# A change to a kernel

A Trainium2 kernel in raw Bass. Each change is traced through the code before it is run; then its result is given, and at the end why.

## The inputs

The reference program's inputs, by name, type and shape:

~~~text
x: float32 [32, 64, 128]
ctx_1024: float32 [32, 64, 128]
L0_xattn_W_Q: float32 [16, 128, 8]
L0_xattn_W_K: float32 [16, 128, 8]
L0_xattn_W_V: float32 [16, 128, 8]
L0_xattn_g_w: float32 [128, 128]
L0_xattn_g_b: float32 [128]
L0_xattn_out_w: float32 [128, 128]
L0_xattn_out_b: float32 [128]
L0_ffn_Wg: float32 [128, 8]
L0_ffn_bg: float32 [8]
L0_ffn_W1: float32 [8, 128, 512]
L0_ffn_b1: float32 [8, 512]
L0_ffn_W2: float32 [8, 512, 128]
L0_ffn_b2: float32 [8, 128]
~~~

## The kernel

This version passes the check below. Parts that the changes do not touch are left out, as marked.

~~~python
from contextlib import ExitStack
import numpy as np
import concourse.bass as bass
# ... lines 4 to 9 stand in the diff
AX = mybir.AxisListType
P = 128
BATCH, SEQ, D = 32, 64, 128
HEADS, HD = 16, 8
TOKENS = BATCH * SEQ
TILES = TOKENS // P
UNIT = 2 * P
UNITS = TOKENS // UNIT
UB = UNIT // SEQ
GROUPS = 4
GH = HEADS // GROUPS
Q = 32
QUARTER = TOKENS // 4
QT = TILES // 4
EXPERTS, HIDDEN = 8, 512
HC = HIDDEN // P
SLOT_TILES = TILES + EXPERTS - 1
ROW = 2 * D + 1
EPS = 1e-5
# ... lines 29 to 37 stand in the diff
    _at += _width
CONST_WIDTH = _at
EARLY_CONSTS = CONST_AT["head_mean"][0]
ATTN_WEIGHTS = ["q", "q_pair_swapped", "k", "k_pair_swapped", "v_transposed", "gate", "out"]
def build(nc, x, ctx, w_attn, g_b, out_b, w_gate, b_gate, w1, b1, w2, b2, consts, out):
    stack = ExitStack()
    with stack:
        def sb(name, shape, dt=F32):
            return stack.enter_context(nc.sbuf_tensor(name, shape, dt))
        def bank(name):
            return stack.enter_context(nc.psum_tensor(name, [P, 512], F32))
        def sem(name):
# ... lines 50 to 52 left out
        wat = sb("wat", [P, len(ATTN_WEIGHTS), P])
        w_v = sb("w_v", [P, P])
        warm = sb("warm", [P, 512], BF16)
# ... lines 56 to 62 stand in the diff
        b1_all = sb("b1_all", [P, EXPERTS * HC])
        b2_all = sb("b2_all", [P, EXPERTS * D])
        x_all = sb("x_all", [P, TILES, D])
        x_plus_b = sb("x_plus_b", [P, TILES, D])
# ... lines 67 to 70 left out
        xn = [sb(f"xn{r}", [P, 2, D]) for r in range(2)]
# ... lines 72 to 74 left out
        k_parts = sb("k_parts", [P, 2, UNIT])
        q_sum = [sb(f"q_sum{r}", [P, UNIT]) for r in range(2)]
        k_sum = [sb(f"k_sum{r}", [P, UNIT]) for r in range(2)]
        q_heads = [sb(f"q_heads{r}", [P, UB, GH, SEQ]) for r in range(2)]
        k_groups = [sb(f"k_groups{r}", [P, GROUPS, UNIT]) for r in range(2)]
        v_batches = [sb(f"v_batches{r}", [P, 2, 2, P]) for r in range(2)]
        sim = [sb(f"sim{j}", [P, 2, 512]) for j in range(2)]
        ret_sum = [sb(f"ret_sum{j}", [P, GH - 1, P]) for j in range(2)]
        retT = sb("retT", [P, TOKENS])
# ... lines 84 to 92 stand in the diff
        mean_var2 = sb("mean_var2", [P, TILES, 2])
# ... lines 94 to 113 stand in the diff
        end_tile = sb("end_tile", [P, EXPERTS])
        base = sb("base", [P, EXPERTS])
        counts_before = sb("counts_before", [P, EXPERTS, TILES])
        place = sb("place", te)
        place_b = sb("place_b", te)
        place_chosen = sb("place_chosen", te)
        slot = sb("slot", [P, TILES])
        slot_i = sb("slot_i", [P, TILES], I32)
        slot_parts_i = sb("slot_parts_i", [P, 2, TILES], I32)
        slot_parts = sb("slot_parts", [P, 2, TILES])
# ... lines 124 to 135 stand in the diff
        w1_now = [sb(f"w1_now{r}", [P, HIDDEN]) for r in range(2)]
        hiddenT = [sb(f"hiddenT{r}", [P, HC, P]) for r in range(2)]
        y_bias = [sb(f"y_bias{r}", [P, D]) for r in range(2)]
        bank_t, bank_q, bank_k, bank_gv = (bank(f"bank_{n}") for n in ("t", "q", "k", "gv"))
        bank_s = [bank(f"bank_s{i}") for i in range(2)]
        bank_o = [bank(f"bank_o{i}") for i in range(2)]
        def const(name, *dims):
            at, width = CONST_AT[name]
            part = cst[:, at:at + width]
            if dims:
                part = part.rearrange("p (a b) -> p a b", a=dims[0])
            return part
        consts_in, late_consts_in, attn_w_in, bias_in, expert_w_in = map(
            sem, ("consts_in", "late_consts_in", "attn_w_in", "bias_in", "expert_w_in"))
        x_in = [sem(f"x_in{c}") for c in range(4)]
        ctx_ld = [sem(f"ctx_ld{r}") for r in range(2)]
        zeroed, warm_zeroed = map(sem, ("zeroed", "warm_zeroed"))
        xb_done = sem("xb_done")
        dve_step = sem("dve_step")
        var_done, std_done, rstd_done = map(sem, ("var_done", "std_done", "rstd_done"))
        wv_done, wv_copied = map(sem, ("wv_done", "wv_copied"))
        xn_done, xT_done, xcT_done = map(sem, ("xn_done", "xT_done", "xcT_done"))
        q_done, k_done, gv_done = map(sem, ("q_done", "k_done", "gv_done"))
        q_rotated, k_rotated, q_summed, k_summed = map(sem, ("q_rotated", "k_rotated", "q_summed", "k_summed"))
        qh_done, kg_done, gv_copied = map(sem, ("qh_done", "kg_done", "gv_copied"))
        scores_done, sim_done, av_done = map(sem, ("scores_done", "sim_done", "av_done"))
        head0_done, head_added, ret_done = map(sem, ("head0_done", "head_added", "ret_done"))
# ... lines 163 to 174 stand in the diff
        slotT_done, slotT_copied, w1_copied = map(sem, ("slotT_done", "slotT_copied", "w1_copied"))
        hidden_done, silu_done, y_done, y_biased, out_done = map(
            sem, ("hidden_done", "silu_done", "y_done", "y_biased", "out_done"))
# ... lines 178 to 182 left out
        def _(sp):
            x_tiles = x.rearrange("(t p) d -> p t d", p=P)
            ctx_units = ctx.rearrange("(m j p) d -> m p j d", p=P, j=2)
            def load_ctx(m, r):
                sp.wait_ge(xT_done, START + m - 1)
                sp.dma_start(ctx_in[r][:, :, :],
# ... lines 189 to 191 left out
            for c in range(4):
                sp.dma_start(x_all[:, QT * c:QT * c + QT, :], x_tiles[:, QT * c:QT * c + QT, :]).then_inc(x_in[c], 16)
                if c == 0:
                    load_ctx(0, 0)
# ... lines 196 to 202 stand in the diff
                load_ctx(m, m % 2)
            sp.dma_start(w1_all[:, :], w1).then_inc(expert_w_in, 16)
            sp.dma_start(w2_all[:, :], w2).then_inc(expert_w_in, 16)
            sp.dma_start(b1_all[:, :], b1).then_inc(expert_w_in, 16)
            sp.dma_start(b2_all[:, :], b2.partition_broadcast(P)).then_inc(expert_w_in, 16)
            row_tiles = token_rows.rearrange("(t p) r -> p t r", p=P)
            for c in range(4):
                sp.wait_ge(xn2_done, c + 1)
                sp.dma_start(row_tiles[:, QT * c:QT * c + QT, 0:2 * D], rows[:, QT * c:QT * c + QT, :]
                             ).then_inc(rows_out, 16)
            sp.wait_ge(weight_done, 1)
            with nc.allow_non_contiguous_dma(reason="one weight per token"):
                sp.dma_start(row_tiles[:, :, 2 * D:ROW], top_weight[:, :].unsqueeze(2)).then_inc(weights_out, 16)
        @block.gpsimd
        def _(pool):
# ... lines 218 to 222 left out
            def add_k(m, r):
                pool.wait_ge(k_rotated, m + 1)
                pool.wait_ge(kg_done, START + m - 1)
                pool.tensor_tensor(k_sum[r][:, :], k_parts[:, 0, :], k_parts[:, 1, :], ALU.add).then_inc(k_summed, 1)
            add_k(0, 0)
            pool.wait_ge(bias_in, 64)
            for c in range(4):
                pool.wait_ge(x_in[c], 16)
                tiles = slice(QT * c, QT * c + QT)
                pool.tensor_tensor(x_plus_b[:, tiles, :], x_all[:, tiles, :],
                                   out_bias[:, :].unsqueeze(1).broadcast_to([P, QT, D]), ALU.add).then_inc(xb_done, 1)
                if c == 0:
                    add_k(1, 1)
            with pool.Fori(0, (UNITS - 2) // 2) as n:
                for r in range(2):
                    add_k(2 * n + 2 + r, r)
            for c in range(4):
                cols = slice(QUARTER * c, QUARTER * c + QUARTER)
# ... lines 241 to 246 stand in the diff
            pool.wait_ge(weights_out, 16)
            def gather(i):
# ... lines 249 to 251 left out
                pool.indirect_dma_start(out=got_rows[u][:, :], out_offset=None, in_=token_rows[:, :],
                                        in_offset=bass.IndirectOffsetOnAxis(ap=indices[:, 0, i:i + 1], axis=0),
# ... lines 254 to 259 stand in the diff
                                        bounds_check=last_row, oob_is_err=False).then_inc(scattered[i % RING], 16)
            AHEAD = RING - 2
            for i in range(AHEAD):
                gather(i)
            for i in range(SLOT_TILES):
                if i + AHEAD < SLOT_TILES:
                    gather(i + AHEAD)
                scatter(i)
            for u in range(RING):
                pool.wait_ge(scattered[u], 16 * len(range(u, SLOT_TILES, RING)))
        @block.scalar
        def _(act):
# ... lines 272 to 274 left out
            act.dma_start(gate_bias[:, :], g_b).then_inc(bias_in, 16)
            def roots(tiles, step):
                act.wait_ge(var_done, step)
                nc.scalar.activation(std[:, tiles], rstd[:, tiles], ACT.Sqrt).then_inc(std_done, 1)
            roots(slice(0, QT), 1)
            act.wait_ge(wv_done, 1)
            nc.scalar.activation(w_v[:, :], bank_gv[:, 0:P], ACT.Copy).then_inc(wv_copied, 1)
            head_mask = const("head_in_group")
            def copy_transposed(m, r):
                act.wait_ge(xT_done, START + m + 1)
                act.wait_ge(gv_done, START + m - 1)
                nc.scalar.activation(xcT[r][:, :], bank_t[:, :], ACT.Copy).then_inc(xcT_done, 1)
# ... lines 287 to 299 left out
            def gate_and_values(m, r):
                act.wait_ge(gv_done, START + m + 1)
                act.wait_ge(av_done, START + 2 * (m - 1))
                nc.scalar.activation(gateT[:, bass.ds(m * UNIT, UNIT)], bank_gv[:, 0:UNIT], ACT.Silu,
                                     bias=gate_bias[:, 0:1])
                values = bank_gv[:, UNIT:2 * UNIT].rearrange("p (j f) -> p j f", j=2)
                nc.scalar.activation(v_batches[r][0:64, :, 0, :], values[0:64], ACT.Copy)
                nc.scalar.activation(v_batches[r][64:128, :, 1, :], values[64:128], ACT.Copy).then_inc(gv_copied, 1)
            def first_head(m, j):
# ... lines 309 to 311 left out
                nc.scalar.activation(ret_sum[j][:, 0, :].rearrange("p (b i) -> p b i", b=2),
                                     bank_o[j][:, :].rearrange("p (b h i) -> p b h i", b=2, h=GH)[:, :, 0, :],
                                     ACT.Copy, scale=head_mask[:, 0:1]).then_inc(head0_done, 1)
# ... lines 315 to 324 left out
            act.wait_ge(bias_in, 64)
# ... lines 326 to 336 left out
            for c in range(4):
                cols = slice(QUARTER * c, QUARTER * c + QUARTER)
                act.wait_ge(ret_done, START + QT * (c + 1))
                act.wait_ge(xb_done, c + 1)
                nc.scalar.activation(squares[:, cols], retT[:, cols], ACT.Square).then_inc(squared, 1)
            act.wait_ge(hvar_eps, 1)
            nc.scalar.activation(head_std[:, :], head_var[:, :], ACT.Sqrt).then_inc(hstd_done, 1)
            def copy_xn2T(c):
# ... lines 345 to 359 stand in the diff
                e = act.value_load(tile_expert[0:1, bass.ds(i, 1)], min_val=0, max_val=EXPERTS - 1)
                act.wait_ge(hidden_done, START + i + 1)
                act.wait_ge(y_done, START + i - 1)
                h_bank = (bank_q, bank_k)[r]
                for c in range(HC):
                    last = nc.scalar.activation(hiddenT[r][:, c, :], h_bank[:, P * c:P * c + P], ACT.Silu,
                                                bias=b1_all[:, bass.ds(e * HC + c, 1)])
# ... lines 367 to 370 left out
        def _(dve):
            steps = [0]
            def chain(ins):
                steps[0] += 1
                ins.then_inc(dve_step, 1)
                dve.wait_ge(dve_step, steps[0])
            nc.vector.memset(warm[:, :], 0.0).then_inc(warm_zeroed, 1)
            def statistics(first, end):
                for t in range(first, end):
                    if t % QT == 0:
                        dve.wait_ge(x_in[t // QT], 16)
# ... lines 382 to 413 left out
            def rotate_qk(m, r):
                dve.wait_ge(q_done, m + 1)
                dve.wait_ge(q_summed, m)
                rotate(q_parts, bank_q, 0).then_inc(q_rotated, 1)
                dve.wait_ge(k_done, m + 1)
                dve.wait_ge(k_summed, m)
                rotate(k_parts, bank_k, 2).then_inc(k_rotated, 1)
# ... lines 421 to 424 left out
            def mask_scores(m, j):
                tile = 2 * m + j
                for gp in range(2):
# ... lines 428 to 430 left out
                    nc.vector.tensor_tensor(sim[j][:, gp, :].rearrange("p (h i) -> p h i", i=SEQ),
                                            bank_s[gp][:, :].rearrange("p (h i) -> p h i", i=SEQ),
                                            causal, ALU.mult).then_inc(sim_done, 1)
            def add_heads(m, j):
# ... lines 435 to 437 left out
                for h in range(1, GH):
                    if h > 1:
                        dve.wait_ge(head_added, 2 * tile + h - 1)
                    before = ret_sum[j][:, h - 1, :].rearrange("p (b i) -> p b i", b=2)
                    after = ret_sum[j][:, h, :] if h < GH - 1 else retT[:, bass.ds(tile * P, P)]
                    ins = nc.vector.scalar_tensor_tensor(
# ... lines 444 to 464 left out
            for g in range(GROUPS):
                last = nc.vector.tensor_copy(k_groups[0][Q * g:Q * g + Q, g, :], k_sum[0][Q * g:Q * g + Q, :])
            last.then_inc(kg_done, 1)
            with dve.Fori(0, (UNITS - 2) // 2) as n:
                for r in range(2):
                    unit(2 * n + r, r, more=2)
# ... lines 471 to 477 stand in the diff
                dve.wait_ge(spread_done, c + 1)
                dve.wait_ge(ret_gated, c + 1)
                if c >= 2:
                    dve.wait_ge(proj_done, c - 1)
                nc.vector.tensor_tensor(attn[c % 2][:, :], (bank_q, bank_k)[c % 2][:, :],
                                        ret_gate[:, QUARTER * c:QUARTER * c + QUARTER], ALU.mult
                                        ).then_inc(attn_done, 1)
            def residual(c):
                tiles = slice(QT * c, QT * c + QT)
                dve.wait_ge(proj_done, c + 1)
                dve.wait_ge(xb_done, c + 1)
                nc.vector.tensor_tensor(rows[:, tiles, D:2 * D],
                                        bank_o[c % 2][:, :].rearrange("p (t d) -> p t d", d=D),
                                        x_plus_b[:, tiles, :], ALU.add).then_inc(x1_done, 1)
                dve.wait_ge(x1_done, c + 1)
                for t in range(QT * c, QT * c + QT):
                    last = nc.vector.bn_stats(stats2[:, t, :], rows[:, t, D:2 * D])
                chain(last)
                for t in range(QT * c, QT * c + QT):
                    last = nc.vector.bn_aggr(mean_var2[:, t, :], stats2[:, t, :])
# ... lines 498 to 535 stand in the diff
            dve.wait_ge(powers_done, 1)
            chain(nc.vector.tensor_reduce(power_sum[:, :], powers[:, :, :], AX.X, ALU.add))
            nc.vector.reciprocal(top_weight[:, :], power_sum[:, :]).then_inc(weight_done, 1)
# ... lines 539 to 589 stand in the diff
                e = dve.value_load(tile_expert[0:1, bass.ds(i, 1)], min_val=0, max_val=EXPERTS - 1)
                dve.wait_ge(hidden_done, START + i - 1)
# ... lines 592 to 596 left out
            def finish(i, r, u):
# ... lines 598 to 602 left out
                nc.vector.scalar_tensor_tensor(out=got_rows[u][:, 0:D], in0=y_bias[r][:, :],
                                               scalar=got_rows[u][:, 2 * D:ROW], in1=got_rows[u][:, D:2 * D],
                                               op0=ALU.mult, op1=ALU.add).then_inc(out_done, 1)
# ... lines 606 to 614 left out
        def _(pe):
            mm = nc.tensor.matmul
            ident = const("ident")
            def keep_warm(n):
                for _ in range(n):
                    mm(bank_s[0][:, :], warm[:, 0:P], warm[:, :], start=True, stop=True)
# ... lines 621 to 624 left out
            mm(bank_gv[:, 0:P], wat[:, 4, :], const("centre"), start=True, stop=True).then_inc(wv_done, 1)
            def turn(m, r, round_):
# ... lines 627 to 629 left out
                for s, src in enumerate((xn[r], ctx_in[r])):
                    for j in range(2):
                        at = s * UNIT + j * P
# ... lines 633 to 649 left out
            def scores(m, r, j):
# ... lines 651 to 653 left out
                for gp in range(2):
                    pe.wait_ge(sim_done, START + 4 * m + 2 * j + gp - 1)
                    for b in range(2):
                        for gi in range(2):
                            at = j * P + b * SEQ
# ... lines 659 to 691 left out
            with pe.Fori(0, (UNITS - 2) // 2) as n:
                unit(2 * n, 0, n)
                unit(2 * n + 1, 1, n + 1)
            unit(UNITS - 2, 0, UNITS // 2 - 1)
            unit(UNITS - 1, 1, 0, more=False)
            pe.wait_ge(late_consts_in, 16)
# ... lines 698 to 711 stand in the diff
                    pe.wait_ge(x1_done, c - 1)
                for t in range(QT):
                    last = mm(bank_o[c % 2][:, P * t:P * t + P], attn[c % 2][:, P * t:P * t + P], wat[:, 6, :],
                              start=True, stop=True)
                last.then_inc(proj_done, 1)
            def turn_xn2(c):
                pe.wait_ge(xn2_done, c + 1)
                if c >= 2:
                    pe.wait_ge(xn2T_copied, c - 1)
                for t in range(QT):
                    last = nc.tensor.transpose(bank_s[c % 2][:, P * t:P * t + P], rows[:, QT * c + t, 0:D], ident)
# ... lines 723 to 730 stand in the diff
            spread(1)
            for c in range(4):
                project_out(c)
                if c + 2 < 4:
                    spread(c + 2)
# ... lines 736 to 739 left out
            turn_xn2(2)
            route(1)
# ... lines 742 to 760 stand in the diff
                pe.wait_ge(got[u], 16 * (round_ + 1))
                pe.wait_ge(slotT_copied, START + i - 1)
                nc.tensor.transpose(bank_s[r][:, 0:P], got_rows[u][:, 0:D], ident).then_inc(slotT_done, 1)
# ... lines 764 to 788 left out
def constants():
    f = np.float32
    p = np.arange(P)
    head, dim = p // HD, p % HD
# ... lines 793 to 796 left out
    scale = length_base.astype(np.float64)[None, :] ** power.astype(np.float64)
    half = HD // 2
    inv_freq = (1.0 / 10000.0 ** (np.arange(half, dtype=np.float64) / half)).astype(f)
    angle = (pos.astype(f)[:, None] * inv_freq[None, :]).astype(np.float64)
    sin, cos = np.sin(angle), np.cos(angle)
    gamma = 1.0 - np.exp(np.linspace(np.log(1.0 / 32.0), np.log(1.0 / 512.0), HEADS)).astype(f)
    gamma = gamma.astype(f).astype(np.float64)[head][:, None]
    sign = np.where(dim % 2 == 0, -1.0, 1.0)[:, None]
    pair = dim // 2
    up, down = gamma ** pos[None, :], gamma ** -pos[None, :].astype(np.float64)
# ... lines 807 to 815 stand in the diff
        "causal": (p % SEQ)[:, None] <= pos[None, :],
        "head_in_group": (head % GH)[:, None] == np.arange(GH)[None, :],
        "centre": np.eye(P) - (head[:, None] == head[None, :]) / HD,
        "head_mean": head_mean,
        "spread": spread,
# ... lines 821 to 831 stand in the diff
        at, width = CONST_AT[name]
        out[:, at:at + width] = full[name]
    return out
def kernel(x, ctx_1024, L0_xattn_W_Q, L0_xattn_W_K, L0_xattn_W_V, L0_xattn_g_w, L0_xattn_g_b, L0_xattn_out_w,
           L0_xattn_out_b, L0_ffn_Wg, L0_ffn_bg, L0_ffn_W1, L0_ffn_b1, L0_ffn_W2, L0_ffn_b2):
    import concourse.bacc as bacc
    from concourse.bass_utils import run_bass_kernel_spmd
    def per_head(w):
        return np.asarray(w).transpose(1, 0, 2).reshape(D, D)
    swap = np.arange(D) ^ 1
    w_q, w_k, w_v = per_head(L0_xattn_W_Q), per_head(L0_xattn_W_K), per_head(L0_xattn_W_V)
# ... lines 843 to 848 stand in the diff
        "w_attn": np.stack(stacked, axis=1),
# ... lines 850 to 856 stand in the diff
        "b2": np.asarray(L0_ffn_b2).reshape(EXPERTS * D),
        "consts": constants(),
# ... lines 859 to 868 left out
~~~

## The check

Each version is built for the chip and then run in the instruction-level simulator with its race detector on. The run must end, and the outputs must be finite and agree with the reference within bounds. A version can fail by a data race, a semaphore race, a deadlock, NaN or inf, wrong values, a read of memory that it has not written, or a refusal by the build. The simulator fills memory that was never written with NaN and refuses most reads of bytes that still belong to an earlier tile.

## Change 1, to the kernel above

~~~diff
--- before.py
+++ after.py
@@ -4,6 +4,7 @@
 from concourse import mybir
 F32 = mybir.dt.float32
 BF16 = mybir.dt.bfloat16
+F16 = mybir.dt.float16
 I32 = mybir.dt.int32
 ALU = mybir.AluOpType
 ACT = mybir.ActivationFunctionType
@@ -29,9 +30,9 @@
 RING = 12
 NO_TOKEN = 1 << 16
 CONST_PARTS = [("ident", P), ("rotary", 4 * SEQ), ("causal", SEQ), ("head_in_group", GH),
-               ("centre", P), ("head_mean", Q), ("spread", 4 * P), ("before", P), ("ones", P),
-               ("iota", P), ("tile_no", TILES), ("expert_rank", EXPERTS), ("tile_edge", TILES),
-               ("not_first_tile", EXPERTS * TILES), ("partition", 1)]
+               ("centre", P), ("head_mean", 2 * Q), ("spread", UNITS * P), ("before", P), ("ones", P),
+               ("iota", P), ("token_number", TILES), ("expert_rank", EXPERTS),
+               ("tile_edge", TILES), ("not_first_tile", EXPERTS * TILES)]
 CONST_AT, _at = {}, 0
 for _name, _width in CONST_PARTS:
     CONST_AT[_name] = (_at, _width)
@@ -56,7 +57,7 @@
         unused = sb("unused", [P, 4])
         gate_bias = sb("gate_bias", [P, 1])
         out_bias = sb("out_bias", [P, D])
-        router_bias = sb("router_bias", [P, EXPERTS])
+        router_bias = sb("router_bias", [P, 1])
         router_w = sb("router_w", [P, Q])
         w1_all = sb("w1_all", [P, EXPERTS * HIDDEN])
         w2_all = sb("w2_all", [P, EXPERTS * HC * D])
@@ -84,9 +85,9 @@
         gateT = sb("gateT", [P, TOKENS])
         ret_gate = sb("ret_gate", [P, TOKENS])
         squares = x_all[:, :, :].rearrange("p t d -> p (t d)")
-        head_var = sb("head_var", [P, 512])
-        head_std = sb("head_std", [P, 512])
-        head_rstd = sb("head_rstd", [P, 512])
+        head_var = sb("head_var", [P, UNIT])
+        head_std = sb("head_std", [P, UNIT])
+        head_rstd = sb("head_rstd", [P, UNIT])
         attn = [sb(f"attn{r}", [P, QUARTER]) for r in range(2)]
         rows = sb("rows", [P, TILES, 2 * D])
         stats2 = sb("stats2", [P, TILES, 6])
@@ -94,20 +95,18 @@
         var_eps2 = sb("var_eps2", [P, TILES])
         std2 = sb("std2", [P, TILES])
         rstd2 = sb("rstd2", [P, TILES])
+        shift2 = sb("shift2", [P, TILES])
         xn2T = retT
         logitsT = sb("logitsT", [P, 512])
         te = [P, TILES, EXPERTS]
-        logits = sb("logits", te)
         top = sb("top", [P, TILES])
         below_top = sb("below_top", te)
         powers = sb("powers", te)
         power_sum = sb("power_sum", [P, TILES])
         top_weight = sb("top_weight", [P, TILES])
-        is_top = sb("is_top", te)
         rank_of_top = sb("rank_of_top", te)
         best_rank = sb("best_rank", [P, TILES])
-        chosen = sb("chosen", te)
-        counts = sb("counts", [P, EXPERTS, TILES])
+        chosen = sb("chosen", te, BF16)
         counts_to = sb("counts_to", [P, EXPERTS, TILES])
         tiles_used = sb("tiles_used", [P, EXPERTS, TILES])
         n_tiles = sb("n_tiles", [P, EXPERTS])
@@ -124,12 +123,12 @@
         past_end = sb("past_end", [P, SLOT_TILES, EXPERTS])
         tile_expert_f = sb("tile_expert_f", [P, SLOT_TILES])
         tile_expert = sb("tile_expert", [P, SLOT_TILES], I32)
-        in_tile = sb("in_tile", [P, TILES, 3, SLOT_TILES], BF16)
-        in_lane = sb("in_lane", [P, TILES, P], BF16)
-        iota_b = sb("iota_b", [P, P], BF16)
-        inverse = sb("inverse", [P, 3, SLOT_TILES])
-        source = sb("source", [P, SLOT_TILES])
-        target = sb("target", [P, SLOT_TILES])
+        is_tile = sb("is_tile", [P, TILES, SLOT_TILES], F16)
+        in_tile = sb("in_tile", [P, TILES, SLOT_TILES], F16)
+        in_lane = sb("in_lane", [P, TILES, P], F16)
+        iota_h = sb("iota_h", [P, P], F16)
+        before_ones = sb("before_ones", [P, 2, P], BF16)
+        no_token = sb("no_token", [P, SLOT_TILES])
         indices = sb("indices", [P, 2, SLOT_TILES], I32)
         got_rows = [sb(f"got_rows{u}", [P, ROW]) for u in range(RING)]
         slotT = [sb(f"slotT{r}", [P, P]) for r in range(2)]
@@ -163,12 +162,14 @@
         squared, ret_gated, hvar_done, hvar_eps, hstd_done, hrstd_done = map(
             sem, ("squared", "ret_gated", "hvar_done", "hvar_eps", "hstd_done", "hrstd_done"))
         spread_done, attn_done, proj_done, x1_done = map(sem, ("spread_done", "attn_done", "proj_done", "x1_done"))
-        var2_done, std2_done, xn2_done, xn2T_done, xn2T_copied = map(
-            sem, ("var2_done", "std2_done", "xn2_done", "xn2T_done", "xn2T_copied"))
+        var2_done, std2_done, rstd2_done, xn2_done, xn2T_done, xn2T_copied = map(
+            sem, ("var2_done", "std2_done", "rstd2_done", "xn2_done", "xn2T_done", "xn2T_copied"))
         logitsT_done, logitsT_copied, logits_turned = map(sem, ("logitsT_done", "logitsT_copied", "logits_turned"))
         below_done, powers_done, weight_done = map(sem, ("below_done", "powers_done", "weight_done"))
-        chosen_done, ranks_done, lanes_done, inverse_done, indices_done = map(
-            sem, ("chosen_done", "ranks_done", "lanes_done", "inverse_done", "indices_done"))
+        converted, chosen_done, ranks_done, slots_done, lanes_done = map(
+            sem, ("converted", "chosen_done", "ranks_done", "slots_done", "lanes_done"))
+        is_tile_done, in_tile_done, inverse_done, indices_done, targets_done = map(
+            sem, ("is_tile_done", "in_tile_done", "inverse_done", "indices_done", "targets_done"))
         rows_out, weights_out = map(sem, ("rows_out", "weights_out"))
         got = [sem(f"got{u}") for u in range(RING)]
         scattered = [sem(f"scattered{u}") for u in range(RING)]
@@ -196,7 +197,7 @@
                     sp.dma_start(wat[:, :, :], w_attn).then_inc(attn_w_in, 16)
             load_ctx(1, 1)
             sp.dma_start(out_bias[:, :], out_b.partition_broadcast(P)).then_inc(bias_in, 16)
-            sp.dma_start(router_bias[:, :], b_gate.partition_broadcast(P)).then_inc(bias_in, 16)
+            sp.dma_start(router_bias[:, :], b_gate).then_inc(bias_in, 16)
             sp.dma_start(router_w[:, :], w_gate).then_inc(bias_in, 16)
             sp.dma_start(cst[:, EARLY_CONSTS:CONST_WIDTH], consts[:, EARLY_CONSTS:CONST_WIDTH]).then_inc(late_consts_in, 16)
             for m in range(2, UNITS):
@@ -241,6 +242,11 @@
                 pool.wait_ge(ret_done, START + QT * (c + 1))
                 pool.wait_ge(gv_copied, 2 * (c + 1))
                 pool.tensor_tensor(ret_gate[:, cols], retT[:, cols], gateT[:, cols], ALU.mult).then_inc(ret_gated, 1)
+            ts = [P, TILES, SLOT_TILES]
+            pool.wait_ge(late_consts_in, 16)
+            pool.wait_ge(is_tile_done, 1)
+            pool.tensor_tensor(in_tile[:, :, :], is_tile[:, :, :], const("token_number").unsqueeze(2).broadcast_to(ts),
+                               ALU.mult).then_inc(in_tile_done, 1)
             last_row = pool.to_reg(TOKENS - 1)
             pool.wait_ge(indices_done, 1)
             pool.wait_ge(rows_out, 64)
@@ -254,6 +260,8 @@
                                         bounds_check=last_row, oob_is_err=False).then_inc(got[u], 16)
             def scatter(i):
                 pool.wait_ge(out_done, i + 1)
+                if i == 0:
+                    pool.wait_ge(targets_done, 1)
                 pool.indirect_dma_start(out=out[:, :],
                                         out_offset=bass.IndirectOffsetOnAxis(ap=indices[:, 1, i:i + 1], axis=0),
                                         in_=got_rows[i % RING][:, 0:D], in_offset=None,
@@ -345,15 +353,32 @@
                 act.wait_ge(xn2T_done, c + 1)
                 nc.scalar.activation(xn2T[:, QUARTER * c:QUARTER * c + QUARTER], bank_s[c % 2][:, :], ACT.Copy
                                      ).then_inc(xn2T_copied, 1)
-            for c in range(4):
+            act.wait_ge(late_consts_in, 16)
+            nc.scalar.activation(before_ones[:, 0, :], const("before"), ACT.Copy).then_inc(converted, 1)
+            nc.scalar.activation(before_ones[:, 1, :], const("ones"), ACT.Copy).then_inc(converted, 1)
+            nc.scalar.activation(iota_h[:, :], const("iota"), ACT.Copy).then_inc(converted, 1)
+            def roots2(c):
                 act.wait_ge(var2_done, c + 1)
                 nc.scalar.activation(std2[:, QT * c:QT * c + QT], var_eps2[:, QT * c:QT * c + QT], ACT.Sqrt
                                      ).then_inc(std2_done, 1)
+            def normalise2(c):
+                act.wait_ge(rstd2_done, c + 1)
+                for t in range(QT * c, QT * c + QT):
+                    last = nc.scalar.activation(rows[:, t, 0:D], rows[:, t, D:2 * D], ACT.Identity,
+                                                bias=shift2[:, t:t + 1], scale=rstd2[:, t:t + 1])
+                last.then_inc(xn2_done, 1)
+            for c in range(4):
+                roots2(c)
+                normalise2(c)
                 if c >= 1:
                     copy_xn2T(c - 1)
             copy_xn2T(3)
+            act.wait_ge(logitsT_done, 1)
+            nc.scalar.activation(logitsT[:, 0:2 * P], bank_gv[:, 0:2 * P], ACT.Identity, bias=router_bias[:, 0:1]
+                                 ).then_inc(logitsT_copied, 1)
             act.wait_ge(below_done, 1)
             nc.scalar.activation(powers[:, :, :], below_top[:, :, :], ACT.Exp).then_inc(powers_done, 1)
+            nc.scalar.activation(unused[:, 2:3], warm[:, 0:1], ACT.Silu)
             act.wait_ge(expert_w_in, 64)
             act.wait_ge(indices_done, 1)
             def silu(i, r):
@@ -471,7 +496,7 @@
             unit(UNITS - 2, 0, more=1)
             unit(UNITS - 1, 1, more=0)
             dve.wait_ge(hvar_done, 1)
-            nc.vector.tensor_scalar(head_var[:, :], bank_t[:, :], EPS, None, ALU.add).then_inc(hvar_eps, 1)
+            nc.vector.tensor_scalar(head_var[:, :], bank_t[:, 0:UNIT], EPS, None, ALU.add).then_inc(hvar_eps, 1)
             dve.wait_ge(hstd_done, 1)
             nc.vector.reciprocal(head_rstd[:, :], head_std[:, :]).then_inc(hrstd_done, 1)
             def close_attention(c):
@@ -498,38 +523,35 @@
                 chain(last)
                 nc.vector.tensor_scalar(var_eps2[:, tiles], mean_var2[:, tiles, 1], EPS, None, ALU.add
                                         ).then_inc(var2_done, 1)
-            def normalise2(c):
+            def invert_std2(c):
                 tiles = slice(QT * c, QT * c + QT)
                 dve.wait_ge(std2_done, c + 1)
                 chain(nc.vector.reciprocal(rstd2[:, tiles], std2[:, tiles]))
-                for t in range(QT * c, QT * c + QT):
-                    last = nc.vector.tensor_scalar(rows[:, t, 0:D], rows[:, t, D:2 * D], mean_var2[:, t, 0:1],
-                                                   rstd2[:, t:t + 1], ALU.subtract, ALU.mult)
-                last.then_inc(xn2_done, 1)
+                nc.vector.scalar_tensor_tensor(out=shift2[:, tiles], in0=mean_var2[:, tiles, 0], scalar=-1.0,
+                                               in1=rstd2[:, tiles], op0=ALU.mult, op1=ALU.mult).then_inc(rstd2_done, 1)
             close_attention(0)
             close_attention(1)
             for c in range(4):
                 residual(c)
                 if c + 2 < 4:
                     close_attention(c + 2)
-                if c >= 1:
-                    normalise2(c - 1)
-            normalise2(3)
+                invert_std2(c)
             dve.wait_ge(late_consts_in, 16)
-            nc.vector.tensor_copy(iota_b[:, :], const("iota"))
+            dve.wait_ge(bias_in, 64)
             dve.wait_ge(logitsT_done, 1)
-            nc.vector.tensor_copy(logitsT[:, :], bank_gv[:, :]).then_inc(logitsT_copied, 1)
+            nc.vector.tensor_scalar(logitsT[:, 2 * P:4 * P], bank_o[0][:, 0:2 * P], router_bias[:, 0:1], None, ALU.add
+                                    ).then_inc(logitsT_copied, 1)
             dve.wait_ge(logits_turned, 1)
-            turned = bank_t[:, :].rearrange("p (k c e) -> p c k e", k=QT, c=4)[:, :, :, 0:EXPERTS]
-            chain(nc.vector.tensor_tensor(
-                logits[:, :, :].rearrange("p (c k) e -> p c k e", c=4), turned,
-                router_bias[:, :].unsqueeze(1).unsqueeze(1).broadcast_to([P, 4, QT, EXPERTS]), ALU.add))
-            chain(nc.vector.tensor_reduce(top[:, :], logits[:, :, :], AX.X, ALU.max))
-            top_b = top[:, :].unsqueeze(2).broadcast_to(te)
-            nc.vector.tensor_tensor(below_top[:, :, :], logits[:, :, :], top_b, ALU.subtract).then_inc(below_done, 1)
-            chain(nc.vector.tensor_tensor(is_top[:, :, :], logits[:, :, :], top_b, ALU.is_equal))
-            chain(nc.vector.tensor_tensor(rank_of_top[:, :, :], is_top[:, :, :],
-                                          const("expert_rank").unsqueeze(1).broadcast_to(te), ALU.mult))
+            def by_quarter(a):
+                return a[:, :, :].rearrange("p (c k) e -> p c k e", c=4)
+            logits = bank_t[:, :].rearrange("p (k c e) -> p c k e", k=QT, c=4)[:, :, :, 0:EXPERTS]
+            chain(nc.vector.tensor_reduce(top[:, :].rearrange("p (c k) -> p c k", c=4), logits, AX.X, ALU.max))
+            top_b = top[:, :].rearrange("p (c k) -> p c k", c=4).unsqueeze(3).broadcast_to([P, 4, QT, EXPERTS])
+            nc.vector.tensor_tensor(by_quarter(below_top), logits, top_b, ALU.subtract).then_inc(below_done, 1)
+            dve.wait_ge(below_done, 1)
+            chain(nc.vector.scalar_tensor_tensor(
+                out=rank_of_top[:, :, :], in0=below_top[:, :, :], scalar=0.0,
+                in1=const("expert_rank").unsqueeze(1).broadcast_to(te), op0=ALU.is_equal, op1=ALU.mult))
             chain(nc.vector.tensor_reduce(best_rank[:, :], rank_of_top[:, :, :], AX.X, ALU.max))
             nc.vector.tensor_tensor(chosen[:, :, :], rank_of_top[:, :, :],
                                     best_rank[:, :].unsqueeze(2).broadcast_to(te), ALU.is_equal).then_inc(chosen_done, 1)
@@ -539,51 +561,49 @@
             dve.wait_ge(chosen_done, 1)
             dve.wait_ge(ranks_done, 1)
             et = [P, EXPERTS, TILES]
-            chain(nc.vector.tensor_copy(counts[:, :, :], bank_k[:, 0:P].rearrange("p (t e) -> p e t", e=EXPERTS)))
-            chain(nc.vector.tensor_tensor_scan(
-                counts_to[:, :, :].rearrange("p e t -> p (e t)"), const("not_first_tile"),
-                counts[:, :, :].rearrange("p e t -> p (e t)"), 0.0, ALU.mult, ALU.add))
+            ranks = bank_q[:, 0:P].rearrange("p (t e) -> p t e", e=EXPERTS)
+            counts = bank_k[:, 0:P]
+            chain(nc.vector.tensor_tensor_scan(counts_to[:, :, :].rearrange("p e t -> p (e t)"),
+                                               const("not_first_tile"), counts, 0.0, ALU.mult, ALU.add))
             chain(nc.vector.tensor_tensor(tiles_used[:, :, :], counts_to[:, :, TILES - 1:TILES].broadcast_to(et),
                                           const("tile_edge").unsqueeze(1).broadcast_to(et), ALU.is_gt))
+            nc.vector.tensor_tensor(counts_before[:, :, :], counts_to[:, :, :],
+                                    counts.rearrange("p (e t) -> p e t", e=EXPERTS), ALU.subtract)
             chain(nc.vector.tensor_reduce(n_tiles[:, :], tiles_used[:, :, :], AX.X, ALU.add))
+            nc.vector.tensor_tensor(place[:, :, :], ranks, counts_before[:, :, :].rearrange("p e t -> p t e"), ALU.add)
             chain(nc.vector.tensor_tensor_scan(end_tile[:, :], const("ones")[:, 0:EXPERTS], n_tiles[:, :],
                                                0.0, ALU.mult, ALU.add))
+            chain(nc.vector.tensor_tensor(base[:, :], end_tile[:, :], n_tiles[:, :], ALU.subtract))
+            chain(nc.vector.scalar_tensor_tensor(out=place_b[:, :, :], in0=base[:, :].unsqueeze(1).broadcast_to(te),
+                                                 scalar=float(P), in1=place[:, :, :], op0=ALU.mult, op1=ALU.add))
+            chain(nc.vector.tensor_tensor(place_chosen[:, :, :], place_b[:, :, :], chosen[:, :, :], ALU.mult))
+            chain(nc.vector.tensor_reduce(slot[:, :], place_chosen[:, :, :], AX.X, ALU.add))
+            chain(nc.vector.tensor_copy(slot_i[:, :], slot[:, :]))
+            nc.vector.tensor_scalar(slot_parts_i[:, 0, :], slot_i[:, :], 7, None, ALU.logical_shift_right)
+            chain(nc.vector.tensor_scalar(slot_parts_i[:, 1, :], slot_i[:, :], P - 1, None, ALU.bitwise_and))
+            nc.vector.tensor_copy(slot_parts[:, :, :], slot_parts_i[:, :, :]).then_inc(slots_done, 1)
+            dve.wait_ge(slots_done, 1)
+            dve.wait_ge(converted, 3)
+            ts = [P, TILES, SLOT_TILES]
+            nc.vector.tensor_tensor(is_tile[:, :, :], slot_parts[:, 0, :].unsqueeze(2).broadcast_to(ts),
+                                    const("iota")[:, 0:SLOT_TILES].unsqueeze(1).broadcast_to(ts), ALU.is_equal
+                                    ).then_inc(is_tile_done, 1)
+            for t in range(TILES):
+                last = nc.vector.tensor_scalar(in_lane[:, t, :], iota_h[:, :], slot_parts[:, 1, t:t + 1], None,
+                                               ALU.is_equal)
+            last.then_inc(lanes_done, 1)
             se = [P, SLOT_TILES, EXPERTS]
             chain(nc.vector.tensor_tensor(past_end[:, :, :],
                                           const("iota")[:, 0:SLOT_TILES].unsqueeze(2).broadcast_to(se),
                                           end_tile[:, :].unsqueeze(1).broadcast_to(se), ALU.is_ge))
             chain(nc.vector.tensor_reduce(tile_expert_f[:, :], past_end[:, :, :], AX.X, ALU.add))
             chain(nc.vector.tensor_scalar(tile_expert[:, :], tile_expert_f[:, :], float(EXPERTS - 1), None, ALU.min))
-            chain(nc.vector.tensor_tensor(base[:, :], end_tile[:, :], n_tiles[:, :], ALU.subtract))
-            chain(nc.vector.tensor_tensor(counts_before[:, :, :], counts_to[:, :, :], counts[:, :, :], ALU.subtract))
-            chain(nc.vector.scalar_tensor_tensor(out=counts_to[:, :, :], in0=base[:, :].unsqueeze(2).broadcast_to(et),
-                                                 scalar=float(P), in1=counts_before[:, :, :],
-                                                 op0=ALU.mult, op1=ALU.add))
-            chain(nc.vector.tensor_tensor(place[:, :, :], bank_q[:, 0:P].rearrange("p (t e) -> p t e", e=EXPERTS),
-                                          counts_to[:, :, :].rearrange("p e t -> p t e"), ALU.add))
-            chain(nc.vector.tensor_tensor(place_chosen[:, :, :], place[:, :, :], chosen[:, :, :], ALU.mult))
-            chain(nc.vector.tensor_reduce(slot[:, :], place_chosen[:, :, :], AX.X, ALU.add))
-            chain(nc.vector.tensor_copy(slot_i[:, :], slot[:, :]))
-            nc.vector.tensor_scalar(slot_parts_i[:, 0, :], slot_i[:, :], 7, None, ALU.logical_shift_right)
-            chain(nc.vector.tensor_scalar(slot_parts_i[:, 1, :], slot_i[:, :], P - 1, None, ALU.bitwise_and))
-            chain(nc.vector.tensor_copy(slot_parts[:, :, :], slot_parts_i[:, :, :]))
-            ts = [P, TILES, SLOT_TILES]
-            for t in range(TILES):
-                nc.vector.tensor_scalar(in_lane[:, t, :], iota_b[:, :], slot_parts[:, 1, t:t + 1], None, ALU.is_equal)
-            chain(nc.vector.tensor_tensor(in_tile[:, :, 2, :], slot_parts[:, 0, :].unsqueeze(2).broadcast_to(ts),
-                                          const("iota")[:, 0:SLOT_TILES].unsqueeze(1).broadcast_to(ts), ALU.is_equal))
-            nc.vector.tensor_tensor(in_tile[:, :, 0, :], in_tile[:, :, 2, :],
-                                    const("tile_no").unsqueeze(2).broadcast_to(ts), ALU.mult)
-            nc.vector.tensor_scalar(in_tile[:, :, 1, :], in_tile[:, :, 2, :], const("partition"), None, ALU.mult
-                                    ).then_inc(lanes_done, 1)
             dve.wait_ge(inverse_done, 1)
-            chain(nc.vector.tensor_copy(inverse[:, :, :], bank_gv[:, 0:3 * SLOT_TILES].rearrange("p (a s) -> p a s", a=3)))
-            chain(nc.vector.scalar_tensor_tensor(out=source[:, :], in0=inverse[:, 0, :], scalar=float(P),
-                                                 in1=inverse[:, 1, :], op0=ALU.mult, op1=ALU.add))
-            chain(nc.vector.scalar_tensor_tensor(out=target[:, :], in0=inverse[:, 2, :], scalar=-float(NO_TOKEN),
-                                                 in1=source[:, :], op0=ALU.mult, op1=ALU.add))
-            nc.vector.tensor_scalar(indices[:, 1, :], target[:, :], float(NO_TOKEN), None, ALU.add)
-            nc.vector.tensor_copy(indices[:, 0, :], source[:, :]).then_inc(indices_done, 1)
+            inverse = bank_gv[:, 0:SLOT_TILES]
+            nc.vector.tensor_scalar(indices[:, 0, :], inverse, 1.0, 0.0, ALU.subtract, ALU.max).then_inc(indices_done, 1)
+            chain(nc.vector.tensor_scalar(no_token[:, :], inverse, 0.0, float(NO_TOKEN), ALU.is_equal, ALU.mult))
+            nc.vector.scalar_tensor_tensor(out=indices[:, 1, :], in0=no_token[:, :], scalar=-1.0, in1=inverse,
+                                           op0=ALU.add, op1=ALU.add).then_inc(targets_done, 1)
             dve.wait_ge(expert_w_in, 64)
             dve.wait_ge(indices_done, 1)
             def fetch_w1(i, r):
@@ -698,14 +718,19 @@
             pe.wait_ge(xcT_done, UNITS)
             for c in range(4):
                 pe.wait_ge(squared, c + 1)
-                last = mm(bank_t[Q * c:Q * c + Q, :], const("head_mean"), squares[:, QUARTER * c:QUARTER * c + QUARTER],
-                          start=True, stop=True)
+                for h in range(2):
+                    at = QUARTER * c + UNIT * h
+                    last = mm(bank_t[Q * c:Q * c + Q, 0:UNIT], const("head_mean", 2)[:, h, :], squares[:, at:at + UNIT],
+                              start=(h == 0), stop=(h == 1))
             last.then_inc(hvar_done, 1)
+            keep_warm(9)
             def spread(c):
                 if c >= 2:
                     pe.wait_ge(attn_done, c - 1)
-                mm((bank_q, bank_k)[c % 2][:, :], const("spread", 4)[:, c, :], head_rstd[:, :],
-                   start=True, stop=True).then_inc(spread_done, 1)
+                for h in range(2):
+                    last = mm((bank_q, bank_k)[c % 2][:, UNIT * h:UNIT * h + UNIT], const("spread", UNITS)[:, 2 * c + h, :],
+                              head_rstd[:, :], start=True, stop=True)
+                last.then_inc(spread_done, 1)
             def project_out(c):
                 pe.wait_ge(attn_done, c + 1)
                 if c >= 2:
@@ -723,8 +748,11 @@
                 last.then_inc(xn2T_done, 1)
             def route(c):
                 pe.wait_ge(xn2T_copied, c + 1)
-                return mm(bank_gv[Q * c:Q * c + Q, :], router_w[:, :], xn2T[:, QUARTER * c:QUARTER * c + QUARTER],
-                          start=True, stop=True)
+                pe.wait_ge(x1_done, 3)
+                for h, bank in enumerate((bank_gv, bank_o[0])):
+                    at = QUARTER * c + 2 * P * h
+                    last = mm(bank[Q * c:Q * c + Q, 0:2 * P], router_w[:, :], xn2T[:, at:at + 2 * P], start=True, stop=True)
+                return last
             pe.wait_ge(bias_in, 64)
             pe.wait_ge(hrstd_done, 1)
             spread(0)
@@ -742,19 +770,23 @@
             turn_xn2(3)
             route(2)
             route(3).then_inc(logitsT_done, 1)
-            pe.wait_ge(logitsT_copied, 1)
+            pe.wait_ge(logitsT_copied, 2)
             for k in range(QT):
                 last = nc.tensor.transpose(bank_t[:, P * k:P * k + P], logitsT[:, P * k:P * k + P], ident)
             last.then_inc(logits_turned, 1)
             pe.wait_ge(chosen_done, 1)
             chosen_cols = chosen[:, :, :].rearrange("p t e -> p (t e)")
-            mm(bank_q[:, 0:P], const("before"), chosen_cols, start=True, stop=True)
-            mm(bank_k[:, 0:P], const("ones"), chosen_cols, start=True, stop=True).then_inc(ranks_done, 1)
+            pe.wait_ge(converted, 3)
+            mm(bank_q[:, 0:P], before_ones[:, 0, :], chosen_cols, start=True, stop=True)
+            mm(bank_k[:, 0:P].rearrange("p (e t) -> p e t", e=EXPERTS), before_ones[:, 1, :],
+               chosen[:, :, :].rearrange("p t e -> p e t"), start=True, stop=True).then_inc(ranks_done, 1)
+            pe.wait_ge(in_tile_done, 1)
             pe.wait_ge(lanes_done, 1)
             for t in range(TILES):
-                last = mm(bank_gv[:, 0:3 * SLOT_TILES], in_lane[:, t, :],
-                          in_tile[:, t, :, :].rearrange("p a s -> p (a s)"), start=(t == 0), stop=(t == TILES - 1))
+                last = mm(bank_gv[:, 0:SLOT_TILES], in_lane[:, t, :], in_tile[:, t, :],
+                          start=(t == 0), stop=(t == TILES - 1))
             last.then_inc(inverse_done, 1)
+            keep_warm(9)
             pe.wait_ge(expert_w_in, 64)
             pe.wait_ge(indices_done, 1)
             def turn_rows(i, r, u, round_):
@@ -807,9 +839,11 @@
     tables = [(cos * scale).T[pair] * up, (sin * scale).T[pair] * up * sign,
               (cos / scale).T[pair] * down, (sin / scale).T[pair] * down * sign]
     quad, lane = p // Q, p % Q
-    head_mean = np.where(head[:, None] == (np.arange(Q) % HEADS)[None, :], 1.0 / HD, 0.0)
-    spread = np.concatenate([((quad == c) & (lane < HEADS))[:, None] * (lane[:, None] == head[None, :])
-                             for c in range(4)], axis=1)
+    mean_of_head = np.where(head[:, None] == np.arange(HEADS)[None, :], 1.0 / HD, 0.0)
+    nothing = np.zeros((P, HEADS))
+    head_mean = np.concatenate([mean_of_head, nothing, nothing, mean_of_head], axis=1)
+    spread = np.concatenate([((quad == m // 2) & (lane // HEADS == m % 2))[:, None] *
+                             ((lane % HEADS)[:, None] == head[None, :]) for m in range(UNITS)], axis=1)
     full = {
         "ident": np.eye(P),
         "rotary": np.concatenate(tables, axis=1),
@@ -821,11 +855,10 @@
         "before": p[:, None] < p[None, :],
         "ones": np.ones((P, P)),
         "iota": np.tile(p, (P, 1)),
-        "tile_no": np.tile(np.arange(TILES), (P, 1)),
+        "token_number": P * np.arange(TILES)[None, :] + p[:, None] + 1,
         "expert_rank": np.tile(EXPERTS - np.arange(EXPERTS), (P, 1)),
         "tile_edge": np.tile(P * np.arange(TILES), (P, 1)),
         "not_first_tile": np.tile(np.arange(EXPERTS * TILES) % TILES != 0, (P, 1)),
-        "partition": p[:, None],
     }
     out = np.zeros((P, CONST_WIDTH), f)
     for name, _ in CONST_PARTS:
@@ -843,6 +876,8 @@
     stacked = [w_q, w_q[:, swap], w_k, w_k[:, swap], w_v.T, np.asarray(L0_xattn_g_w).T, np.asarray(L0_xattn_out_w).T]
     router = np.zeros((D, Q), np.float32)
     router[:, :EXPERTS] = np.asarray(L0_ffn_Wg)
+    router_bias = np.zeros((4, Q), np.float32)
+    router_bias[:, :EXPERTS] = np.asarray(L0_ffn_bg)
     arrays = {
         "x": np.asarray(x).reshape(TOKENS, D),
         "ctx": np.asarray(ctx_1024).reshape(TOKENS, D),
@@ -850,7 +885,7 @@
         "g_b": np.asarray(L0_xattn_g_b).reshape(D, 1),
         "out_b": np.asarray(L0_xattn_out_b),
         "w_gate": router,
-        "b_gate": np.asarray(L0_ffn_bg),
+        "b_gate": router_bias.reshape(P, 1),
         "w1": np.asarray(L0_ffn_W1).transpose(1, 0, 2).reshape(D, EXPERTS * HIDDEN),
         "b1": np.asarray(L0_ffn_b1).reshape(EXPERTS * HC, P).T,
         "w2": np.asarray(L0_ffn_W2).reshape(EXPERTS, HC, P, D).transpose(2, 0, 1, 3).reshape(P, EXPERTS * HC * D),
~~~

### Trace

1. Hunks in order.
 - Imports: adds `F16`.
 - Constants: `head_mean` 2*Q, `spread` UNITS*P, `token_number` for `tile_no`, `partition` dropped.
 - Buffers: `router_bias` [P,1]; `head_var/std/rstd` [P,256]; `shift2`, `is_tile`, `iota_h`, `before_ones`, `no_token` added; `logits`, `is_top`, `counts`, `inverse`, `source`, `target` dropped; `chosen` BF16, `in_tile` and `in_lane` F16.
 - Semaphores: `rstd2_done`, `converted`, `slots_done`, `is_tile_done`, `in_tile_done`, `targets_done` added.
 - SP: `b_gate` loaded as a column.
 - Pool: builds `in_tile`; first scatter waits `targets_done`.
 - ACT: conversions, `normalise2`, half of `logitsT`, a Silu into `unused`.
 - DVE: `invert_std2`, other half of `logitsT`, routing from PSUM, indices.
 - PE: head variance in halves, `spread` in halves, `route` into `bank_gv` and `bank_o[0]`, two `keep_warm(9)`, new rank and inverse matmuls.
 - Host: matching tables.

2. Space. `spread` grows by 2048 bytes and `head_mean` by 128. The three head buffers give back 3072, `logits`, `is_top` and `counts` 1536, and `in_tile` shrinks from 2208 to 736 beside a 736-byte `is_tile`. Usage falls.

3. Head variance. `const("head_mean", 2)[:, h, :]` is [P,32]; h=0 fills columns 0..15 and h=1 columns 16..31. For c=0, h=0 has `start=(h == 0)` and writes rows 0..31, columns 0..255; h=1 adds its zeros and means. For c=3 the rows are 96..127. Does one group's start wipe another? Each pair closes before the next, and the Trainium skill's page on PSUM makes the clear cover only the written quadrants of the bank. All 128 rows of `bank_t[:, 0:UNIT]` are written, so `head_rstd` is fully defined.

4. Spread. m = 2c+h selects `(quad == m // 2) & (lane // HEADS == m % 2)`, which is row 32c+16h+head, exactly where step 3 put it. For c=3, h=1, m=7 and columns 256..511 of `bank_k` follow. The second `start=True` in the bank clears bits, not data, and nothing accumulates there afterwards. `spread_done` rides the second matmul.

5. First `keep_warm(9)` writes `bank_s[0]`. Could DVE still read scores there? The loop above waited `squared` up to 4; ACT's fourth square waits `ret_done` for all tiles, which DVE raises after `mask_scores`. Ordered.

6. Normalisation loop. DVE runs `residual(c)`, `close_attention(c+2)`, `invert_std2(c)`; ACT runs `roots2(c)`, `normalise2(c)`, `copy_xn2T(c-1)`. For c=0: `var2_done` 1, `std2_done` 1, `rstd2` chained, `shift2` raises `rstd2_done` 1, ACT writes `rows[:, t, 0:D]` and raises `xn2_done` 1. The bias and scale are [P,1] fp32, legal for an activation; x·rstd − mean·rstd is the old value. `rows[:, t, D:2 * D]` was complete before `rstd2_done`.

7. Does this loop stall? `close_attention(2)` needs `spread(2)`, issued after `project_out(0)`, whose `attn_done` 1 comes first. `close_attention(3)` needs `proj_done` 2 and `spread(3)`, after `project_out(1)`. `project_out(3)` needs `attn_done` 4 and `x1_done` 2; both precede `invert_std2(1)`. ACT's `copy_xn2T(0)` needs `xn2T_done` 1, hence `turn_xn2(0)` with `xn2_done` 1 only. `turn_xn2(2)` needs `xn2T_copied` 1 and `xn2_done` 3, which ACT yields after `copy_xn2T(0)`. No cycle in the printed lines.

8. `route` now waits `x1_done` 3, needing `project_out(2)`. If `route(0)` stood before that, PE would wait on itself. Lines 736 to 739 are left out; they hold the early turns and `route(0)`. The printed tail, `turn_xn2(2)`, `route(1)`, `turn_xn2(3)`, `route(2)`, `route(3)`, is after the loop. `route(0)` cannot be placed from print, so a small doubt stays. The wait itself protects `bank_o[0]`: its last reader is `residual(2)`, whose addition raises `x1_done` 3.

9. xn2T aliases retT. `copy_xn2T(0)` follows `rstd2_done` 2, raised after `close_attention(3)`, which waits `ret_gated` 4; ACT's squares are covered by `squared` 4, `hvar_done` and then `hvar_eps` 1, which ACT waited. The bytes are free.

10. Logits. ACT copies `bank_gv` columns 0..255, DVE `bank_o[0]` columns 0..255 into `logitsT` 256..511: different banks. `logitsT_done` is on the last `bank_o[0]` matmul and the page on TensorE gives matmuls program-order completion, so both banks are full. PE waits for 2, so both increments are needed. `router_bias` row 32c+e holds bias e, and both engines waited `bias_in` 64. Padding columns give zeros.

11. Top expert. `logits` is a [P,4,4,8] PSUM view; the reduction writes `top` as [P,4,4], and the subtraction has one PSUM input. `below_top == 0` holds exactly at maxima, times rank 8..1; `best_rank` breaks ties. `dve.wait_ge(below_done, 1)` orders the read.

12. Ranks. `before_ones` and `chosen` are both BF16 with 0/1 values, summed in fp32; PE waits `converted` 3. The `bank_k` output is reordered to (e t), matching `not_first_tile`, whose zeros fall at each t=0. The scan, `counts_before` and `place` each take only one PSUM tensor, respecting the PSUM page's limit. Unchained `counts_before` is followed by chained `n_tiles` on strict-FIFO DVE before `place` reads it; `place` likewise by `end_tile` before `place_b`. `place_b` = 128·base + rank + earlier counts: the old formula.

13. Inverse. DVE writes `is_tile`, Pool waits `is_tile_done` and multiplies by 1..2048, SBUF only. Is 2048 exact in F16? It is a power of two, and integers below it fit eleven significant bits. PE waits `in_tile_done` and `lanes_done`; one token per slot makes the sum exact. Pool reaches this without needing PE's inverse, so no cycle. `bank_gv` was read by ACT before `logitsT_copied` 2.

14. Indices. An empty slot has 0: gather index max(−1,0)=0, scatter 65536−1+0=65535, above `last_row`, hence skipped. Token 2047 has 2048: 2047 in both. Could PE overwrite `bank_gv` after `indices_done` while DVE still reads it for targets? Printed, PE then writes only `bank_s` by `turn_rows`; hidden matmuls need the `w1_now` copies that DVE makes after the target instructions. The hidden matmul's own wait is left out, but its operand comes from DVE's later code. Pool's first scatter waits `targets_done`.

15. Second `keep_warm(9)`: `bank_s[0]` was last read by `copy_xn2T(2)`, and `route(2)` waited `xn2T_copied` 3. `unused[:, 2:3]` is a dead write inside [P,4]; `warm` was zeroed long before on a chain ACT has followed.

16. Weighing. No fault is established. The riskiest new access is `bank_gv` being read after `indices_done`, closed by DVE's later `fetch_w1` and `targets_done`; next is `bank_o[0]` in `route`, closed by `pe.wait_ge(x1_done, 3)`, with the unseen place of `route(0)` as remaining doubt. A pass is forecast.

Verdict before the run: it passes the check (chance of passing: 84 in 100).

### Result

The version passed the check.

## Why change 1 passed

A near version failed with a data race:

~~~text
PsumBankConflict: PSUM bank conflict (core 0): Activation READ(bank_gv) and the earlier DVE READ(bank_gv) both use PSUM bank 3, partitions 0-31, and nothing orders them: the earlier instruction is DVE instruction #216 and engine Activation is only synchronized with DVE instructions through #215.
[cut]
~~~

From that version to this one:

~~~diff
--- before.py
+++ after.py
@@ -540,5 +540,5 @@
             dve.wait_ge(bias_in, 64)
             dve.wait_ge(logitsT_done, 1)
-            nc.vector.tensor_scalar(logitsT[:, 2 * P:4 * P], bank_gv[:, 2 * P:4 * P], router_bias[:, 0:1], None, ALU.add
+            nc.vector.tensor_scalar(logitsT[:, 2 * P:4 * P], bank_o[0][:, 0:2 * P], router_bias[:, 0:1], None, ALU.add
                                     ).then_inc(logitsT_copied, 1)
             dve.wait_ge(logits_turned, 1)
@@ -749,6 +749,9 @@
             def route(c):
                 pe.wait_ge(xn2T_copied, c + 1)
-                return mm(bank_gv[Q * c:Q * c + Q, :], router_w[:, :], xn2T[:, QUARTER * c:QUARTER * c + QUARTER],
-                          start=True, stop=True)
+                pe.wait_ge(x1_done, 3)
+                for h, bank in enumerate((bank_gv, bank_o[0])):
+                    at = QUARTER * c + 2 * P * h
+                    last = mm(bank[Q * c:Q * c + Q, 0:2 * P], router_w[:, :], xn2T[:, at:at + 2 * P], start=True, stop=True)
+                return last
             pe.wait_ge(bias_in, 64)
             pe.wait_ge(hrstd_done, 1)
~~~

After `logitsT_done`, ACT and DVE each add the router bias to one half of the logits with nothing ordering them. That is safe here, where each half covers all four quadrants, only if the halves lie in different PSUM banks. `for h, bank in enumerate((bank_gv, bank_o[0])):` puts them there. ACT then reads `bank_gv[:, 0:2 * P]` while DVE reads `bank_o[0][:, 0:2 * P]`.

The near version kept both halves in `bank_gv`, with DVE reading `bank_gv[:, 2 * P:4 * P]`. Its message names an Activation READ and a DVE READ of `bank_gv`, bank 3, partitions 0-31, with nothing ordering them. The message gives no columns; the pair is likely ACT's columns 0 to 255 against DVE's 256 to 511.

The deciding rule stands in the message and in the Trainium skill's PSUM page: two engines collide on the same bank and quadrant even when both only read and the columns are disjoint. On a chip the near version would therefore be at risk of `PSUM_COLLISION` (not run).

Borrowing `bank_o[0]` also needs its last reader gone. `pe.wait_ge(x1_done, 3)` ensures that, because `residual(2)` raises the third `x1_done`. `pe.wait_ge(logitsT_copied, 2)` then collects both copies.

The trace in hindsight. The forecast was right. Step 10 decided it: it placed the two copies in "different banks", though without stating that two unordered reads of one bank would already conflict. Step 8 rightly closed the reuse of `bank_o[0]` through `x1_done` 3. Step 16 ranked the later read of `bank_gv` first and left out the ACT and DVE pair that failed in the near version.



Step 8 guessed at left-out lines for the place of `route(0)`; the run ended, so the stall it feared did not occur. Step 14 rested on left-out lines for the hidden matmul's operands and for later writes of `bank_gv`; the pass shows no conflict there in the simulator.

To carry over. When one PSUM result is split so that ACT and DVE evacuate halves at the same time, check that the halves lie in different banks, since disjoint columns of one bank and quadrant still conflict. If a second bank is borrowed, check that the writer waits for its previous reader.
